# A change to a kernel

A Trainium2 kernel in raw Bass. Each change is traced through the code before it is run; then its result is given, and at the end why.

## The inputs

From the reference program:

~~~python
kernel_name = 'mk_metaformer_d1_conv_nhwc128_r4_95fa12'
_drawn_inputs = setup_inputs
def setup_inputs(seed: int=0):
    np.random.seed(seed)
    _w = jnp.asarray
    def _rec_inputs():
        import jax
        import jax.numpy as jnp
        _gk = jax.random.key(seed)
        x = -0.000125 + 0.9999 * jax.random.normal(jax.random.fold_in(_gk, 1), (16, 32, 32, 32), jnp.float32)
        return x
    x = _rec_inputs()
    def _L0_conv_setup():
        import jax, jax.numpy as jnp
        import numpy as np
        N, C, H, W = (16, 32, 32, 32)
        key = jax.random.key(seed)
        ks = jax.random.split(key, 11)
        u = lambda k, shape: jax.random.uniform(k, shape, jnp.float32, 0.1, 0.9)
        return {'x': jax.random.normal(ks[0], (N, C, H, W), jnp.float32), 'Wq': jax.random.normal(ks[1], (C, C), jnp.float32) / np.float32(np.sqrt(C)), 'Wk': jax.random.normal(ks[2], (C, C), jnp.float32) / np.float32(np.sqrt(C)), 'Wv': jax.random.normal(ks[3], (C, C), jnp.float32) / np.float32(np.sqrt(C)), 'rq': u(ks[4], (C, H, H)), 'rk': u(ks[5], (C, H, H)), 'rv': u(ks[6], (C, H, H)), 'Gq': u(ks[7], (1,)), 'Gk': u(ks[8], (1,)), 'Gv1': u(ks[9], (1,)), 'Gv2': u(ks[10], (1,))}
    _L0_conv_all = _L0_conv_setup()
    _L0_conv_in = {k: v for k, v in _L0_conv_all.items() if k in ('Wq', 'Wk', 'Wv', 'rq', 'rk', 'rv', 'Gq', 'Gk', 'Gv1', 'Gv2')}
    del _L0_conv_all
    def _L0_ffn_setup():
        import jax, jax.numpy as jnp
        import numpy as np
        BN_EPS = 1e-05
        key = jax.random.key(seed)
        k1, k2, k3 = jax.random.split(key, 3)
        B, T, I, H = (16, 512, 32, 32)
        x = jax.random.normal(k1, (B, T, I), dtype=jnp.float32)
        W = jax.random.normal(k2, (H, I), dtype=jnp.float32) * (1.0 / np.sqrt(I))
        V = jnp.linalg.qr(jax.random.normal(k3, (H, H), dtype=jnp.float32))[0]
        gamma = jnp.ones((H,), dtype=jnp.float32)
        beta = jnp.zeros((H,), dtype=jnp.float32)
        return {'x': x, 'W': W, 'V': V, 'gamma': gamma, 'beta': beta}
    _L0_ffn_all = _L0_ffn_setup()
    _L0_ffn_in = {k: v for k, v in _L0_ffn_all.items() if k in ('W', 'V', 'gamma', 'beta')}
    del _L0_ffn_all
    return {'x': x, 'L0_conv_Wq': _L0_conv_in['Wq'], 'L0_conv_Wk': _L0_conv_in['Wk'], 'L0_conv_Wv': _L0_conv_in['Wv'], 'L0_conv_rq': _L0_conv_in['rq'], 'L0_conv_rk': _L0_conv_in['rk'], 'L0_conv_rv': _L0_conv_in['rv'], 'L0_conv_Gq': _L0_conv_in['Gq'], 'L0_conv_Gk': _L0_conv_in['Gk'], 'L0_conv_Gv1': _L0_conv_in['Gv1'], 'L0_conv_Gv2': _L0_conv_in['Gv2'], 'L0_ffn_W': _L0_ffn_in['W'], 'L0_ffn_V': _L0_ffn_in['V'], 'L0_ffn_gamma': _L0_ffn_in['gamma'], 'L0_ffn_beta': _L0_ffn_in['beta']}
def setup_inputs(seed=0):
    import zlib
    import numpy as np
    out = dict(_drawn_inputs(seed))
    spreads = {'L0_ffn_gamma': (1.0, 0.6), 'L0_ffn_beta': (0.0, 0.456)}
    factors = {'L0_conv_rq': 3.801, 'L0_conv_rk': 6.431}
    for name, (base, spread) in spreads.items():
        noise = np.random.default_rng([zlib.crc32(name.encode()), seed]).standard_normal(out[name].shape)
        drawn = base * np.exp(spread * noise) if base else spread * noise
        out[name] = jnp.asarray(drawn.astype(out[name].dtype))
    for name, factor in factors.items():
        out[name] = (out[name] * factor).astype(out[name].dtype)
    return out
~~~

## The kernel

This version passes the check below. Parts that the changes do not touch are left out, as marked.

~~~python
from contextlib import ExitStack
import concourse.bass as bass
from concourse import mybir
P = 128
G = 4
Q = 4
C = 32
COLS = Q * C * C
IMG = C * C
BANK = 512
ROWS = 4
STREAMS = 4
SEG = C // STREAMS
GROUPS = SEG // ROWS
UNITS = 2 * Q
HALF = C // 2
PIECES4 = C // ROWS
CHUNKS = 4
RUN = 2
WARM = 9
ROUNDS = WARM + SEG
SEGMENTS = C * STREAMS
LN_PARTS = [(0, 0, 16), (0, 16, 16), (1, 0, 32), (2, 0, 32), (3, 0, 32)]
ON_DVE = [(0, 3), (1, 1), (1, 3), (2, 1), (2, 3)]
PIECES = [(0, 4), (4, 2), (6, 2)]
STORES = [(0, 0, 4), (2, 4, 4)]
AGREE = 2.0 ** -18
LN1_EPS = 1e-6
LN2_EPS = 1e-5
BN_EPS = 1e-5
ALU = mybir.AluOpType
ACT = mybir.ActivationFunctionType
# ... lines 33 to 35 left out
AX_X = mybir.AxisListType.X
def metaformer_kernel(nc, x, Wq, Wk, Wv, rq, rk, rv, Gq, Gk, Gv1, Gv2, W, V, gamma, beta, out):
# ... lines 38 to 40 left out
    with ExitStack() as ctx:
        def sb(name, shape, dt=F32):
            return ctx.enter_context(nc.sbuf_tensor(name, shape, dt))
        def sem(name):
            return ctx.enter_context(nc.semaphore(name))
# ... lines 46 to 67 left out
        first_sums = att_tile[:, 0:Q * BANK].rearrange("p (q i j) -> p q i j", q=Q, i=HALF)
# ... lines 69 to 71 left out
        wx_q = att_tile[:, :].rearrange("p (i q c) -> p i q c", i=C, q=Q)
# ... lines 73 to 76 left out
        square = sb("square", [P, 2, IMG])
# ... lines 78 to 91 left out
        nought = sb("nought", [P, C])
        ones = sb("ones", [P, 1])
        blank = sb("blank", [P, BANK], BF16)
        bn = sb("bn", [P, UNITS, 6])
        bnv = sb("bnv", [P, 8])
        std, scl, shift = (bnv[:, k:k + 1] for k in range(5, 8))
        from_half = sb("from_half", [P, 2])
# ... lines 99 to 101 left out
        bn_eps = sb("bn_eps", [P, 1])
# ... lines 103 to 107 left out
        ps = ctx.enter_context(nc.psum_tensor("ps", [P, 8, BANK], F32))
# ... lines 109 to 113 left out
        u_product u_half rel_product rel_ready score_a score_b_low score_b_high score_sum score_max score_shifted
        score_exp weight_sum weight_recip weights weights_dve wsum_product early_product early_ready value_product value_ready
        relv_product relv_ready first_sums x2_added x2_ready t_sum t_mean t_centred t_squared t_sum2 t_std t_rstd t_norm
        t_turned wx_product wx_ready bn_part bn_group  bn_mean bn_mean_s bn_off bn_spread
        bn_var bn_std bn_rstd bn_scale bn_shift half_product first_beta first_shift seeded_act
        warm_zero warmed seeded preact state turned_back added_dve added_pool stored
        diff_d diff_sum agreed agree_count flag
        f_marked f_start f_seeded f_preact f_state f_turned""".split()
        S = {n: sem(n) for n in names}
        block = ctx.enter_context(nc.Block())
        def bank(k):
            return ps[:, k, :]
        def group(g):
            return slice(C * g, C * (g + 1))
        SCORE_A, SCORE_B = 2, 0
        SIDE = [6, 7]
        R_BANK = 0
        EARLY_BANKS = [0, 1, 6, 7]
        EARLY = len(EARLY_BANKS)
        WSUM_BANK = [0, 4]
        WX_BANK = [2, 3]
        def wait_y(eng, q):
            if q in (1, 2):
                eng.wait_ge(S["y_ready_pool"], q)
            else:
                eng.wait_ge(S["y_ready_dve"], {0: 2, 3: 3}[q])
        def in_pairs(t):
            return t.rearrange("p (b jp i t) -> p b i jp t", b=2, i=HALF, t=RUN)
        def by_pairs(t):
            return t.rearrange("p i (jp t) -> p i jp t", t=RUN)
        def recip_of(n):
            return soft[:, 1, n // 2, HALF * (n % 2):HALF * (n % 2 + 1)].unsqueeze(2).unsqueeze(3).broadcast_to([P, HALF, C // RUN, RUN])
        def wait_weights(eng, n):
            eng.wait_ge(S["weights_dve" if n % 2 else "weights"], 2 * (n // 2 + 1))
        def unit(t, k):
            return t[:, k % Q, HALF * (k // Q):HALF * (k // Q + 1), :]
        def by_row(t, k):
            return t[:, HALF * (k // Q):HALF * (k // Q + 1), k % Q, :]
        def side_bank(n):
            return bank(SIDE[n % 2])
        def ln_scale(eng, n, done):
            q, row, k = LN_PARTS[n]
            eng.tensor_tensor(y[:, q, row:row + k, :], centred[:, q, row:row + k, :],
                              stat[:, 3, q, row:row + k].unsqueeze(2).broadcast_to([P, k, C]),
                              ALU.mult).then_inc(S[done], 1)
        def round_row(t):
            return (t - WARM) % SEG
        def side(t):
            return ((t - WARM) // SEG) % 2
        def state_out(t, r):
            if t >= WARM:
                return states[:, SEG * r + round_row(t), :, :]
            return warm[:, side(t), r, :, 1:C + 1]
        def state_in(t, r):
            if round_row(t) == 0:
                return start_state(side(t - 1), r)
            return state_out(t - 1, r)
        def start_state(k, r):
            if r == 0:
                return warm[:, k, STREAMS - 1, :, 0:C]
            return warm[:, k, r - 1, :, 1:C + 1]
        def order(t):
            moved = (t - WARM) // SEG - (-WARM) // SEG
            return [(moved + i) % STREAMS for i in range(STREAMS)]
        def count(t, r):
            return STREAMS * t + order(t).index(r) + 1
        STORED = 16 * len(STORES) * STREAMS
        FINAL_SIDE = side(WARM - 1)
        WARM_BANK = 0
        SEEDS = []
# ... lines 184 to 187 left out
        SEED_OF = [None] + [n for n, (t, k) in enumerate(SEEDS) for _ in range(k)]
        def rec_bank(t, r):
            return 2 * r + round_row(t) // ROWS
        def rec_slot(t, r):
            k = round_row(t) % ROWS
            return ps[:, rec_bank(t, r), P * k:P * (k + 1)]
        def seed_place(n, r):
            t, k = SEEDS[n]
            row, at = SEG * r + round_row(t), round_row(t) % ROWS
            return (bank(rec_bank(t, r))[:, P * at:P * (at + k)],
                    wx[:, row:row + k, :].rearrange("p i m -> p (i m)"))
        WARM_BANK = rec_bank(1, order(1)[-1])
        ACT_SEEDED = [(0, order(1)[-1])]
        DVE_SEEDED = [(n, r) for n in range(len(SEEDS)) for r in order(SEEDS[n][0]) if (n, r) not in ACT_SEEDED]
        def wait_seeded(eng, n, r):
            if (n, r) in ACT_SEEDED:
                eng.wait_ge(S["seeded_act"], ACT_SEEDED.index((n, r)) + 1)
            else:
                eng.wait_ge(S["seeded"], DVE_SEEDED.index((n, r)) + 1)
        def added_on_dve(n, r):
            return (n, order(WARM).index(r)) in ON_DVE
        ADDS = [(n, r) for n in range(len(PIECES)) for r in order(WARM)]
        def wait_added(eng, n, r):
            for own in (True, False):
                before = [k for k, a in enumerate([a for a in ADDS if added_on_dve(*a) == own]) if a[1] == r and a[0] <= n]
                if before:
                    eng.wait_ge(S["added_dve"] if own else S["added_pool"], before[-1] + 1)
        @block.sync
        def _(sp):
            def load_x(n):
                q, row, k = LN_PARTS[n]
                sp.dma_start(xin[:, q, row:row + k, :].rearrange("p i j -> p (i j)"),
                             x_dram[q][:, C * row:C * (row + k)]).then_inc(S[f"x_in{n}"], 16)
            def load_small(k, w, done):
                sp.dma_start(wsmall[:, k, :], bass.AP(w.tensor, 0, [[0, G], [C, C], [1, C]])).then_inc(S[done], 16)
            def load_gate(k, gate, done):
                sp.dma_start(gates[:, k:k + 1], bass.AP(gate.tensor, 0, [[0, P], [1, 1]])).then_inc(S[done], 16)
            def spread_y(q):
                sp.wait_ge(S["y_turned_act"], 2 * (q + 1))
                sp.wait_ge(S[f"spread_zero{q}"], 2 if q in (0, 3) else 1)
                for g in range(G):
                    sp.dma_start(spread4[group(g), q, g, :], turned_y[q][group(g), :]).then_inc(S[f"y_in{q}"], 16)
            def spread_att(n):
                wait_weights(sp, n)
                half, gs = n // 2, slice(2 * (n % 2), 2 * (n % 2) + 2)
                sp.wait_ge(S["score_b_high" if half else "score_a"], 1)
                sp.wait_ge(S["rel_product"], PIECES4 // 2 * (half + 1))
                for q in range(Q):
                    sp.dma_start(spread4[group(q), gs, q, BANK * half:BANK * (half + 1)],
                                 rel_tile[group(q), IMG * n:IMG * (n + 1)].rearrange("p (g k) -> p g k", g=2)
                                 ).then_inc(S[f"att_in{half}"], 16)
# ... lines 239 to 277 left out
        def turn_back(row, k, r):
            rows = slice(SEG * r + row, SEG * r + row + k)
            at = P * (SEG * r + row)
            return nc.vector.transpose(back[:, at:at + P * k].rearrange("p (q i j) -> p i q j", q=Q, i=k),
                                       states[:, rows, :, :])
        def add_back(eng, row, k, r):
            rows = slice(SEG * r + row, SEG * r + row + k)
            at = P * (SEG * r + row)
            return eng.tensor_tensor(result[:, :, rows, :], back[:, at:at + P * k].rearrange("p (q i j) -> p q i j", q=Q, i=k),
                                     x2[:, :, rows, :], ALU.add)
        @block.gpsimd
        def _(pool):
# ... lines 290 to 294 left out
            def ln_centre(n):
                q = LN_PARTS[n][0]
                pool.wait_ge(S["ln_sum"], n + 1)
                nc.gpsimd.tensor_scalar(stat[:, 1, q, :], stat[:, 0, q, :], 1.0 / C, None, ALU.mult).then_inc(S["ln_mean"], 1)
                pool.wait_ge(S["ln_mean"], q)
                nc.gpsimd.tensor_tensor(centred[:, q, :, :], xin[:, q, :, :], stat[:, 1, q, :].unsqueeze(2).broadcast_to([P, C, C]),
                                        ALU.subtract).then_inc(S["ln_centred"], 1)
# ... lines 302 to 310 left out
            nc.gpsimd.memset(w_bd[:, :, :], 0.0).then_inc(S["zeros"], 1)
            pool.wait_ge(S["zeros"], 1)
            pool.wait_ge(S["wv_set"], 1)
            for g in range(G):
                nc.gpsimd.tensor_copy(w_bd[group(g), :, group(g)], wturned[group(g), :, :]).then_inc(S["w_set"], 1)
            pool.wait_ge(S["w_set"], G)
            nc.gpsimd.memset(average[:, :, :], 0.0).then_inc(S["zeros"], 1)
            nc.gpsimd.memset(ln2_eps[:, :], LN2_EPS).then_inc(S["eps2_set"], 1)
            nc.gpsimd.memset(bn_eps[:, :], BN_EPS).then_inc(S["bn_eps_set"], 1)
            nc.gpsimd.memset(ones[:, :], 1.0).then_inc(S["ones_set"], 1)
            nc.gpsimd.memset(blank[:, :], 0.0).then_inc(S["blank_set"], 1)
            nc.gpsimd.memset(warm[:, :, :, :, :], 0.0).then_inc(S["warm_zero"], 1)
            pool.wait_ge(S["zeros"], 2)
            for k in range(1 - G, G):
                nc.gpsimd.affine_select(out=average[:, :, :], in_=average[:, :, :], compare_op=ALU.not_equal,
                                        fill=1.0 / G, base=C * k, pattern=[[-C, G], [-1, C]],
                                        channel_multiplier=1).then_inc(S["average_set"], 1)
                pool.wait_ge(S["average_set"], k + G)
            def shift_scores(n):
                pool.wait_ge(S["score_max"], n + 1)
                nc.gpsimd.tensor_tensor(att_m[:, n, :, :], att_m[:, n, :, :],
                                        soft[:, 0, n, :].unsqueeze(2).broadcast_to([P, C, C]),
                                        ALU.subtract).then_inc(S["score_shifted"], 1)
            def weigh(n):
                pool.wait_ge(S["weight_recip"], n + 1)
                for g in range(2):
                    nc.gpsimd.tensor_tensor(turned_att[:, n, g, :, :, :], by_pairs(att[:, n, g, :, :]), recip_of(2 * n + g), ALU.mult
                                            ).then_inc(S["weights"], 1)
# ... lines 339 to 342 left out
            shift_scores(3)
            weigh(2)
            def sums_add(k):
                pool.wait_ge(S["first_sums"], k + 1)
                nc.gpsimd.tensor_tensor(unit(x2, k), first_sums[:, k, :, :], unit(x2, k), ALU.add).then_inc(S["x2_added"], 1)
            def centre(k):
                pool.wait_ge(S["t_sum"], k + 1)
                nc.gpsimd.tensor_scalar(stat2[:, 1, k, :], stat2[:, 0, k, :], 1.0 / C, None, ALU.mult).then_inc(S["t_mean"], 1)
                pool.wait_ge(S["t_mean"], k + 1)
                nc.gpsimd.tensor_tensor(unit(x2n, k), unit(x2, k), stat2[:, 1, k, :].unsqueeze(2).broadcast_to([P, HALF, C]),
                                        ALU.subtract).then_inc(S["t_centred"], 1)
            def scale(k):
                pool.wait_ge(S["t_rstd"], k + 1)
                pool.wait_ge(S["t_squared"], k + 1)
                nc.gpsimd.tensor_tensor(unit(x2n, k), unit(x2n, k), stat2[:, 3, k, :].unsqueeze(2).broadcast_to([P, HALF, C]),
                                        ALU.mult).then_inc(S["t_norm"], 1)
            sums_add(0)
            sums_add(1)
            sums_add(2)
            centre(0)
            sums_add(3)
            centre(1)
            centre(2)
            scale(0)
            centre(3)
            scale(1)
            scale(2)
            centre(4)
            scale(3)
            centre(5)
            centre(6)
            scale(4)
            centre(7)
            scale(5)
            scale(6)
            scale(7)
            for n, r in ADDS:
                if not added_on_dve(n, r):
                    pool.wait_ge(S["turned_back"], ADDS.index((n, r)) + 1)
                    add_back(nc.gpsimd, *PIECES[n], r).then_inc(S["added_pool"], 1)
        @block.scalar
        def _(act):
# ... lines 385 to 400 left out
            def ln_std(n):
                q, row, k = LN_PARTS[n]
                act.wait_ge(S["ln_sum2"], n + 1)
                act.wait_ge(S["eps1_set"], 1)
                nc.scalar.activation(stat[:, 3, q, row:row + k], stat[:, 2, q, row:row + k], ACT.Sqrt,
                                     bias=ln1_eps[:, :], scale=1.0 / C).then_inc(S["ln_std"], 1)
            def spread_out(k, at):
                act.wait_ge(S["gates_in"], 32)
                act.wait_ge(S["wqk_in"], 32)
                nc.scalar.activation(spread[group(k), :].rearrange("p (g c) -> p g c", g=G),
                                     wsmall[group(k), at, :].unsqueeze(1).broadcast_to([C, G, C]), ACT.Identity,
                                     scale=gates[group(k), k:k + 1]).then_inc(S["w_spread"], 1)
            def u_half(q, k):
                act.wait_ge(S["u_product"], 2 * q + k + 1)
                nc.scalar.copy(u_tile[:, IMG * q + BANK * k:IMG * q + BANK * (k + 1)], bank(SIDE[k])).then_inc(S["u_half"], 1)
            def rel_out(n):
                rows = slice(ROWS * (n % 4), ROWS * (n % 4 + 1))
                act.wait_ge(S["rel_product"], n + 1)
                nc.scalar.copy(rel[:, n // 4, :, rows, :], side_bank(n).rearrange("p (i g j) -> p g i j", i=ROWS, g=G)
                               ).then_inc(S["rel_ready"], 1)
            def score_exp(n):
                act.wait_ge(S["score_shifted"], n + 1)
                nc.scalar.activation(att_tile[:, IMG * n:IMG * (n + 1)], att_tile[:, IMG * n:IMG * (n + 1)], ACT.Exp
                                     ).then_inc(S["score_exp"], 1)
            def value_out(n):
                act.wait_ge(S["value_product"], n - EARLY + 1)
                nc.scalar.copy(v_tile[:, BANK * n:BANK * (n + 1)], bank(n)).then_inc(S["value_ready"], 1)
            def turn_y(q):
                wait_y(act, q)
                if q == 2:
                    act.wait_ge(S["r_product"], 1)
                if q == 3:
                    act.wait_ge(S["y_in0"], 16 * G)
                for b in range(2):
                    nc.scalar.copy(in_pairs(turned_y[q])[:, b], by_pairs(y[:, q, HALF * b:HALF * (b + 1), :])).then_inc(S["y_turned_act"], 1)
# ... lines 436 to 485 left out
            nc.scalar.preload_act_table(ACT.Sqrt)
            def sums_out(k):
                act.wait_ge(S["wsum_product"], 1)
                act.wait_ge(S["relv_ready"], 4)
                nc.scalar.copy(first_sums[:, k, :, :], ps[:, 0:4, :].rearrange("p b (j q i) -> p q i (b j)", q=Q, i=HALF)[:, k]
                               ).then_inc(S["first_sums"], 1)
            def t_square(k):
                act.wait_ge(S["t_centred"], k + 1)
                if k >= 2:
                    act.wait_ge(S["t_sum2"], k - 1)
                nc.scalar.activation(square[:, k % 2, 0:BANK].rearrange("p (i j) -> p i j", j=C),
                                     unit(x2n, k), ACT.Square).then_inc(S["t_squared"], 1)
            def t_std(k):
                act.wait_ge(S["t_sum2"], k + 1)
                act.wait_ge(S["eps2_set"], 1)
                nc.scalar.activation(stat2[:, 3, k, :], stat2[:, 2, k, :], ACT.Sqrt,
                                     bias=ln2_eps[:, :], scale=1.0 / C).then_inc(S["t_std"], 1)
            def wx_out(k):
                act.wait_ge(S["wx_product"], k + 1)
                if k >= UNITS - 2:
                    act.wait_ge(S["bn_part"], k + 1)
                nc.scalar.copy(by_row(wx_q, k), bank(WX_BANK[k % 2]).rearrange("p (i c) -> p i c", c=C)).then_inc(S["wx_ready"], 1)
            sums_out(0)
            sums_out(1)
            sums_out(2)
            sums_out(3)
            t_square(0)
            t_std(0)
            t_square(1)
            t_square(2)
            t_std(1)
            t_std(2)
            t_square(3)
            t_std(3)
            wx_out(0)
            t_square(4)
            t_std(4)
            t_square(5)
            t_square(6)
            wx_out(1)
            t_std(5)
            t_square(7)
            wx_out(2)
            t_std(6)
            wx_out(3)
            t_std(7)
            wx_out(4)
            wx_out(5)
            wx_out(6)
            wx_out(7)
            act.wait_ge(S["bn_var"], 1)
            act.wait_ge(S["bn_eps_set"], 1)
            nc.scalar.activation(std, ps[:, 7, 1:2], ACT.Sqrt, bias=bn_eps[:, :]).then_inc(S["bn_std"], 1)
            nc.scalar.activation(table_load[:, :], bn_eps[:, :], ACT.Sigmoid)
            act.wait_ge(S["bn_shift"], 1)
            def act_seeds(n):
                for m, r in ACT_SEEDED:
                    if m == n:
                        if rec_bank(SEEDS[n][0], r) == WARM_BANK:
                            act.wait_ge(S["warmed"], 1)
                        out, rows = seed_place(n, r)
                        nc.scalar.activation(out, rows, ACT.Identity, bias=shift, scale=scl
                                             ).then_inc(S["seeded_act"], 1)
# ... lines 549 to 572 left out
        def _(dve):
            nc.vector.memset(spread4[:, 0, 0:2, :], 0.0).then_inc(S["spread_zero0"], 1)
            def ln_sum(n):
                q, row, k = LN_PARTS[n]
                rows = slice(row, row + k)
                dve.wait_ge(S[f"x_in{n}"], 16)
                nc.vector.tensor_reduce(stat[:, 0, q, rows], xin[:, q, rows, :], AX_X, ALU.add).then_inc(S["ln_sum"], 1)
            def ln_centre(n):
                q, row, k = LN_PARTS[n]
                rows = slice(row, row + k)
                dve.wait_ge(S["ln_sum"], n + 1)
                nc.vector.scalar_tensor_tensor(out=centred[:, q, rows, :],
                                               in0=stat[:, 0, q, rows].unsqueeze(2).broadcast_to([P, k, C]), scalar=-1.0 / C,
                                               in1=xin[:, q, rows, :], op0=ALU.mult, op1=ALU.add).then_inc(S["ln_centred_dve"], 1)
            def ln_sum2(n):
                q, row, k = LN_PARTS[n]
                dve.wait_ge(S["ln_squared"], n + 1)
                nc.vector.tensor_reduce(stat[:, 2, q, row:row + k],
                                        square[:, n % 2, 0:C * k].rearrange("p (i j) -> p i j", j=C),
                                        AX_X, ALU.add).then_inc(S["ln_sum2"], 1)
            def ln_rstd(n):
                q, row, k = LN_PARTS[n]
                dve.wait_ge(S["ln_std"], n + 1)
                nc.vector.reciprocal(stat[:, 3, q, row:row + k], stat[:, 3, q, row:row + k]).then_inc(S["ln_rstd"], 1)
            def ln_out(n):
                dve.wait_ge(S["ln_rstd"], n + 1)
                ln_scale(nc.vector, n, "y_ready_dve")
# ... lines 600 to 622 left out
            def early_out(n):
                dve.wait_ge(S["early_product"], n + 1)
                nc.vector.tensor_copy(v_tile[:, BANK * n:BANK * (n + 1)], bank(EARLY_BANKS[n])).then_inc(S["early_ready"], 1)
# ... lines 626 to 641 left out
            def score_max(n):
                dve.wait_ge(S["score_sum"], n + 1)
                nc.vector.tensor_reduce(soft[:, 0, n, :], att_m[:, n, :, :], AX_X, ALU.max).then_inc(S["score_max"], 1)
            def weight_sum(n):
                dve.wait_ge(S["score_exp"], n + 1)
                nc.vector.tensor_reduce(soft[:, 1, n, :], att_m[:, n, :, :], AX_X, ALU.add).then_inc(S["weight_sum"], 1)
                dve.wait_ge(S["weight_sum"], n + 1)
                nc.vector.reciprocal(soft[:, 1, n, :], soft[:, 1, n, :]).then_inc(S["weight_recip"], 1)
            def relv_out(n):
                rows = slice(ROWS * n, ROWS * (n + 1))
                dve.wait_ge(S["relv_product"], n + 1)
                nc.vector.tensor_tensor(x2[:, :, rows, :], bank(4 + n % 4).rearrange("p (i q j) -> p q i j", i=ROWS, q=Q),
                                        xin[:, :, rows, :], ALU.add).then_inc(S["relv_ready"], 1)
            def weigh(n):
                dve.wait_ge(S["weight_recip"], n + 1)
                for g in range(2):
                    nc.vector.tensor_tensor(turned_att[:, n, g, :, :, :], by_pairs(att[:, n, g, :, :]), recip_of(2 * n + g), ALU.mult
                                            ).then_inc(S["weights_dve"], 1)
# ... lines 660 to 673 left out
            for n in range(PIECES4 // 2):
                relv_out(n)
            def residual(k):
                q = k % Q
                dve.wait_ge(S["relv_ready"], PIECES4)
                dve.wait_ge(S["wsum_product"], 2)
                first = WSUM_BANK[1]
                nc.vector.tensor_tensor(unit(x2, k),
                                        ps[:, first:first + 4, :].rearrange("p b (j q i) -> p q i (b j)", q=Q, i=HALF)[:, q],
                                        unit(x2, k), ALU.add).then_inc(S["x2_ready"], 1)
            def t_sum(k):
                if k < Q:
                    dve.wait_ge(S["x2_added"], k + 1)
                else:
                    dve.wait_ge(S["x2_ready"], k + 1 - Q)
                nc.vector.tensor_reduce(stat2[:, 0, k, :], unit(x2, k), AX_X, ALU.add).then_inc(S["t_sum"], 1)
            def t_sum2(k):
                dve.wait_ge(S["t_squared"], k + 1)
                nc.vector.tensor_reduce(stat2[:, 2, k, :], square[:, k % 2, 0:BANK].rearrange("p (m j) -> p m j", j=C),
                                        AX_X, ALU.add).then_inc(S["t_sum2"], 1)
            def t_rstd(k):
                dve.wait_ge(S["t_std"], k + 1)
                nc.vector.reciprocal(stat2[:, 3, k, :], stat2[:, 3, k, :]).then_inc(S["t_rstd"], 1)
            def t_turn(k):
                dve.wait_ge(S["t_norm"], k + 1)
                nc.vector.transpose(by_row(tokens, k), unit(x2n, k)).then_inc(S["t_turned"], 1)
            def bn_part(k):
                if k < UNITS - 2:
                    dve.wait_ge(S["wx_ready"], k + 1)
                    nc.vector.bn_stats(bn[:, k, :], by_row(wx_q, k)).then_inc(S["bn_part"], 1)
                else:
                    dve.wait_ge(S["wx_product"], k + 1)
                    nc.vector.bn_stats(bn[:, k, :], bank(WX_BANK[k % 2])).then_inc(S["bn_part"], 1)
            relv_out(4)
            relv_out(5)
            t_sum(0)
            relv_out(6)
            t_sum(1)
            relv_out(7)
            t_sum(2)
            t_sum2(0)
            t_sum(3)
            t_rstd(0)
            t_sum2(1)
            t_turn(0)
            t_sum2(2)
            t_rstd(1)
            residual(4)
            t_rstd(2)
            t_sum(4)
            t_sum2(3)
            residual(5)
            t_rstd(3)
            t_sum(5)
            t_turn(1)
            residual(6)
            t_sum2(4)
            t_sum(6)
            residual(7)
            t_rstd(4)
            t_sum(7)
            t_turn(2)
            t_sum2(5)
            t_turn(3)
            t_turn(4)
            t_rstd(5)
            t_sum2(6)
            bn_part(0)
            t_sum2(7)
            bn_part(1)
            t_rstd(6)
            bn_part(2)
            t_rstd(7)
            t_turn(5)
            bn_part(3)
            t_turn(6)
            bn_part(4)
            t_turn(7)
            bn_part(5)
            bn_part(6)
            bn_part(7)
            gmean, gvar, off, spr, negmean = (bnv[:, k:k + 1] for k in range(5))
            dve.wait_ge(S["bn_part"], UNITS)
            nc.vector.bn_aggr(bnv[:, 0:2], bn[:, :, :]).then_inc(S["bn_group"], 1)
            dve.wait_ge(S["bn_mean"], 1)
            nc.vector.tensor_tensor(off, gmean, ps[:, 7, 0:1], ALU.subtract).then_inc(S["bn_off"], 1)
            nc.vector.tensor_scalar(negmean, ps[:, 7, 0:1], -1.0, None, ALU.mult).then_inc(S["bn_mean_s"], 1)
            dve.wait_ge(S["bn_off"], 1)
            nc.vector.scalar_tensor_tensor(out=spr, in0=off, scalar=off, in1=gvar, op0=ALU.mult,
                                           op1=ALU.add).then_inc(S["bn_spread"], 1)
            dve.wait_ge(S["bn_std"], 1)
            dve.wait_ge(S["affine_in"], 32)
            nc.vector.reciprocal(std, std).then_inc(S["bn_rstd"], 1)
            dve.wait_ge(S["bn_rstd"], 1)
            nc.vector.tensor_tensor(scl, std, affine[:, 0:1], ALU.mult).then_inc(S["bn_scale"], 1)
            dve.wait_ge(S["bn_scale"], 1)
            dve.wait_ge(S["bn_mean_s"], 1)
            dve.wait_ge(S["first_beta"], 1)
            nc.vector.scalar_tensor_tensor(out=first_shift, in0=scl, scalar=negmean, in1=first_beta, op0=ALU.mult,
                                           op1=ALU.add).then_inc(S["first_shift"], 1)
            nc.vector.scalar_tensor_tensor(out=shift, in0=scl, scalar=negmean, in1=affine[:, 1:2], op0=ALU.mult,
                                           op1=ALU.add).then_inc(S["bn_shift"], 1)
            dve.wait_ge(S["bn_shift"], 1)
            def seed(n, r):
                out, rows = seed_place(n, r)
                return nc.vector.tensor_scalar(out, rows, scl, shift, ALU.mult, ALU.add)
            def seeds(n):
                for r in [r for m, r in DVE_SEEDED if m == n]:
                    if n == 0 and rec_bank(1, r) == WARM_BANK:
                        dve.wait_ge(S["warmed"], 1)
                    if n >= 2:
                        dve.wait_ge(S["state"], count(SEEDS[n - 1][0] - 1, r))
                    seed(n, r).then_inc(S["seeded"], 1)
# ... lines 787 to 813 left out
            with dve.If(repeat == 1):
                PASS = SEG * STREAMS
# ... lines 816 to 831 left out
        def _(pe):
# ... lines 833 to 837 left out
            def keep_warm(k, n):
                for _ in range(n):
                    ins = nc.tensor.matmul(bank(k), xin[:, 0, 0:4, :].rearrange("p i j -> p (i j)"),
                                           xin[:, 0, 0:16, :].rearrange("p i j -> p (i j)"),
                                           start=True, stop=True)
                return ins
            def relative_factor():
                pe.wait_ge(S["w_spread"], 2)
                pe.wait_ge(S["r_in_s"], 16 * 2)
                for k in range(2):
                    ins = nc.tensor.matmul(bank(R_BANK + k), spread[:, :], r_in[:, BANK * k:BANK * (k + 1)],
                                           start=True, stop=True)
                ins.then_inc(S["r_product"], 1)
# ... lines 851 to 861 left out
            def score(half, j, q):
                first = SCORE_B if half else SCORE_A
                at = G * HALF * (j % 8)
                return nc.tensor.matmul(ps[group(q), first + j // 8, at:at + G * HALF].rearrange("p (g i) -> p g i", g=G),
                                        u[:, q, :, j], y_bd[:, q, :, half, j // RUN, :, j % RUN],
                                        start=True, stop=True)
            def scores(half, js):
                for j in js:
                    for q in range(Q):
                        ins = score(half, j, q)
                return ins
# ... lines 873 to 881 left out
            def project_values(n, at, done):
                for k in range(ROWS):
                    j = ROWS * n + k
                    for q in range(Q):
                        ins = nc.tensor.matmul(bank(at)[group(q), P * k:P * (k + 1)], y[:, q, :, j],
                                               w_bd[:, 0, :], start=True, stop=True)
                ins.then_inc(S[done], 1)
# ... lines 889 to 900 left out
            def weighted_sums(half):
                first = WSUM_BANK[half]
                for j in range(C):
                    if half and j % 8 == 0:
                        pe.wait_ge(S["relv_ready"], 5 + j // 8)
                    at = Q * HALF * (j % 8)
                    for g in range(G):
                        ins = nc.tensor.matmul(ps[group(g), first + j // 8, at:at + Q * HALF].rearrange("p (q i) -> p q i", q=Q),
                                               v_t[:, j, g, :], att_bd[:, g, :, half, j // RUN, :, j % RUN],
                                               start=True, stop=True)
                ins.then_inc(S["wsum_product"], 1)
            def project_wx(k):
                pe.wait_ge(S["t_turned"], k + 1)
                if k < 2:
                    pe.wait_ge(S["x2_added"], Q)
                else:
                    pe.wait_ge(S["wx_ready"], k - 1)
                nc.tensor.matmul(bank(WX_BANK[k % 2]), w_bd[:, 1, :], by_row(tokens, k),
                                 start=True, stop=True).then_inc(S["wx_product"], 1)
            pe.wait_ge(S["x_in0"], 16)
            keep_warm(2, 4)
# ... lines 922 to 960 left out
            weighted_sums(1)
            def blank_banks(ks):
                for k in ks:
                    ins = nc.tensor.matmul(bank(k), blank[:, 0:P], blank[:, :], start=True, stop=True)
                return ins
            pe.wait_ge(S["blank_set"], 1)
            pe.wait_ge(S["x2_added"], Q)
            blank_banks([0, 1] + [WARM_BANK] * 8)
            project_wx(0)
            blank_banks([WARM_BANK] * 4)
            project_wx(1)
            pe.wait_ge(S["x2_ready"], Q)
            blank_banks([4, 5, 6, 7] + [WARM_BANK] * 6)
            project_wx(2)
            blank_banks([WARM_BANK] * 2)
# ... lines 976 to 980 left out
            blank_banks([WARM_BANK] * 6)
            pe.wait_ge(S["bn_group"], 1)
            avg = average[:, :, :].rearrange("p g c -> p (g c)")
            nc.tensor.matmul(ps[:, 7, 0:1], avg, bnv[:, 0:1], start=False, stop=True,
                             skip_group_check=True).then_inc(S["bn_mean"], 1)
            blank_banks([WARM_BANK] * 2)
            pe.wait_ge(S["bn_spread"], 1)
            nc.tensor.matmul(ps[:, 7, 1:2], avg, bnv[:, 3:4], start=False, stop=True,
                             skip_group_check=True).then_inc(S["bn_var"], 1)
            blank_banks([WARM_BANK] * 8).then_inc(S["warmed"], 1)
            for t in range(1, ROUNDS):
                for r in order(t):
# ... lines 993 to 996 left out
                    nc.tensor.matmul(rec_slot(t, r), w_bd[:, 2, :], state_in(t, r), start=False, stop=True,
                                     skip_group_check=True).then_inc(S["preact"], 1)
            pe.wait_ge(S["agreed"], 1)
            nc.tensor.matmul(ps[0:1, 0, 0:1], agreed[:, :], ones[:, :], start=True, stop=True).then_inc(S["agree_count"], 1)
            pe.wait_ge(S["flag"], 1)
            repeat = pe.value_load(repeat_flag[0:1, 0:1], min_val=0, max_val=1)
# ... lines 1003 to 1016 left out
_INS = ["x", "L0_conv_Wq", "L0_conv_Wk", "L0_conv_Wv", "L0_conv_rq", "L0_conv_rk", "L0_conv_rv", "L0_conv_Gq",
        "L0_conv_Gk", "L0_conv_Gv1", "L0_conv_Gv2", "L0_ffn_W", "L0_ffn_V", "L0_ffn_gamma", "L0_ffn_beta"]
_OUTS = [((16, 32, 32, 32), "float32")]
def kernel(**inputs):
# ... lines 1021 to 1026 left out
    for name in _INS:
        a = _np.ascontiguousarray(inputs[name])
        arrays[f"in_{name}_dram"] = a
        args.append(nc.dram_tensor(f"in_{name}_dram", a.shape, _mybir.dt.from_np(a.dtype), kind="ExternalInput").ap())
    for i, (shape, dtype) in enumerate(_OUTS):
        dt = _mybir.dt.from_np(_np.dtype(dtype))
        args.append(nc.dram_tensor(f"out_{i}_dram", shape, dt, kind="ExternalOutput").ap())
# ... lines 1034 to 1038 left out
~~~

## The check

Each version is built for the chip and then run in the instruction-level simulator with its race detector on. The run must end, and the outputs must be finite and agree with the reference within bounds. A version can fail by a data race, a semaphore race, a deadlock, NaN or inf, wrong values, a read of memory that it has not written, or a refusal by the build. The simulator fills memory that was never written with NaN and refuses most reads of bytes that still belong to an earlier tile.

## Change 1, to the kernel above

~~~diff
--- before.py
+++ after.py
@@ -92,7 +92,15 @@
         nought = sb("nought", [P, C])
         ones = sb("ones", [P, 1])
         blank = sb("blank", [P, BANK], BF16)
-        bn = sb("bn", [P, UNITS, 6])
+        bn = sb("bn", [P, UNITS - Q, 6])
+        sums = sb("sums", [P, 2, Q])
+        folded = sb("folded", [P, 2, 2])
+        folded2 = sb("folded2", [P, 2])
+        pivot = sb("pivot", [P, 3])
+        negpivot, off_first, off_first_sq = (pivot[:, n:n + 1] for n in range(3))
+        halves = sb("halves", [P, 2, 2])
+        off = sb("off", [P, 2])
+        off_sq = sb("off_sq", [P, 2])
         bnv = sb("bnv", [P, 8])
         std, scl, shift = (bnv[:, k:k + 1] for k in range(5, 8))
         from_half = sb("from_half", [P, 2])
@@ -114,7 +122,7 @@
         u_product u_half rel_product rel_ready score_a score_b_low score_b_high score_sum score_max score_shifted
         score_exp weight_sum weight_recip weights weights_dve wsum_product early_product early_ready value_product value_ready
         relv_product relv_ready first_sums x2_added x2_ready t_sum t_mean t_centred t_squared t_sum2 t_std t_rstd t_norm
-        t_turned wx_product wx_ready bn_part bn_group  bn_mean bn_mean_s bn_off bn_spread
+        t_turned wx_product wx_ready bn_pivot wx_squared bn_folded bn_folded2 bn_off_first bn_off_sq bn_first bn_part bn_group  bn_mean bn_mean_s bn_off bn_spread
         bn_var bn_std bn_rstd bn_scale bn_shift half_product first_beta first_shift seeded_act
         warm_zero warmed seeded preact state turned_back added_dve added_pool stored
         diff_d diff_sum agreed agree_count flag
@@ -131,6 +139,8 @@
         EARLY_BANKS = [0, 1, 6, 7]
         EARLY = len(EARLY_BANKS)
         WSUM_BANK = [0, 4]
+        SUMS_POOL = [2, 3]
+        SUMS_DVE = [k for k in range(UNITS) if k not in SUMS_POOL]
         WX_BANK = [2, 3]
         def wait_y(eng, q):
             if q in (1, 2):
@@ -149,6 +159,11 @@
             return t[:, k % Q, HALF * (k // Q):HALF * (k // Q + 1), :]
         def by_row(t, k):
             return t[:, HALF * (k // Q):HALF * (k // Q + 1), k % Q, :]
+        def wait_x2(eng, k):
+            if k in SUMS_POOL:
+                eng.wait_ge(S["x2_added"], SUMS_POOL.index(k) + 1)
+            else:
+                eng.wait_ge(S["x2_ready"], SUMS_DVE.index(k) + 1)
         def side_bank(n):
             return bank(SIDE[n % 2])
         def ln_scale(eng, n, done):
@@ -323,7 +338,7 @@
             pool.wait_ge(S["zeros"], 2)
             for k in range(1 - G, G):
                 nc.gpsimd.affine_select(out=average[:, :, :], in_=average[:, :, :], compare_op=ALU.not_equal,
-                                        fill=1.0 / G, base=C * k, pattern=[[-C, G], [-1, C]],
+                                        fill=0.5 / G, base=C * k, pattern=[[-C, G], [-1, C]],
                                         channel_multiplier=1).then_inc(S["average_set"], 1)
                 pool.wait_ge(S["average_set"], k + G)
             def shift_scores(n):
@@ -343,7 +358,7 @@
             shift_scores(3)
             weigh(2)
             def sums_add(k):
-                pool.wait_ge(S["first_sums"], k + 1)
+                pool.wait_ge(S["first_sums"], SUMS_POOL.index(k) + 1)
                 nc.gpsimd.tensor_tensor(unit(x2, k), first_sums[:, k, :, :], unit(x2, k), ALU.add).then_inc(S["x2_added"], 1)
             def centre(k):
                 pool.wait_ge(S["t_sum"], k + 1)
@@ -356,26 +371,37 @@
                 pool.wait_ge(S["t_squared"], k + 1)
                 nc.gpsimd.tensor_tensor(unit(x2n, k), unit(x2n, k), stat2[:, 3, k, :].unsqueeze(2).broadcast_to([P, HALF, C]),
                                         ALU.mult).then_inc(S["t_norm"], 1)
-            sums_add(0)
-            sums_add(1)
+            centre(0)
             sums_add(2)
-            centre(0)
+            centre(1)
             sums_add(3)
-            centre(1)
             centre(2)
+            centre(3)
             scale(0)
-            centre(3)
             scale(1)
             scale(2)
+            scale(3)
             centre(4)
-            scale(3)
             centre(5)
             centre(6)
+            centre(7)
             scale(4)
-            centre(7)
             scale(5)
             scale(6)
             scale(7)
+            pool.wait_ge(S["wx_squared"], Q)
+            pool.wait_ge(S["bn_pivot"], 1)
+            nc.gpsimd.tensor_tensor(folded[:, :, :], sums[:, :, 0:2], sums[:, :, 2:4], ALU.add).then_inc(S["bn_folded"], 1)
+            pool.wait_ge(S["bn_folded"], 1)
+            nc.gpsimd.tensor_tensor(folded2[:, :], folded[:, :, 0], folded[:, :, 1], ALU.add).then_inc(S["bn_folded2"], 1)
+            pool.wait_ge(S["bn_folded2"], 1)
+            nc.gpsimd.tensor_scalar(off_first, folded2[:, 0:1], 1.0 / (Q * BANK), negpivot, ALU.mult, ALU.add).then_inc(S["bn_off_first"], 1)
+            nc.gpsimd.tensor_scalar(halves[:, 0, 0:1], folded2[:, 0:1], 1.0 / (Q * BANK), None, ALU.mult).then_inc(S["bn_first"], 1)
+            pool.wait_ge(S["bn_off_first"], 1)
+            nc.gpsimd.tensor_tensor(off_first_sq, off_first, off_first, ALU.mult).then_inc(S["bn_off_sq"], 1)
+            pool.wait_ge(S["bn_off_sq"], 1)
+            nc.gpsimd.tensor_scalar(halves[:, 0, 1:2], folded2[:, 1:2], 1.0 / (Q * BANK), off_first_sq, ALU.mult, ALU.subtract
+                                    ).then_inc(S["bn_first"], 1)
             for n, r in ADDS:
                 if not added_on_dve(n, r):
                     pool.wait_ge(S["turned_back"], ADDS.index((n, r)) + 1)
@@ -486,6 +512,7 @@
             nc.scalar.preload_act_table(ACT.Sqrt)
             def sums_out(k):
                 act.wait_ge(S["wsum_product"], 1)
+                act.wait_ge(S["x2_ready"], Q - len(SUMS_POOL))
                 act.wait_ge(S["relv_ready"], 4)
                 nc.scalar.copy(first_sums[:, k, :, :], ps[:, 0:4, :].rearrange("p b (j q i) -> p q i (b j)", q=Q, i=HALF)[:, k]
                                ).then_inc(S["first_sums"], 1)
@@ -503,10 +530,20 @@
             def wx_out(k):
                 act.wait_ge(S["wx_product"], k + 1)
                 if k >= UNITS - 2:
-                    act.wait_ge(S["bn_part"], k + 1)
-                nc.scalar.copy(by_row(wx_q, k), bank(WX_BANK[k % 2]).rearrange("p (i c) -> p i c", c=C)).then_inc(S["wx_ready"], 1)
-            sums_out(0)
-            sums_out(1)
+                    act.wait_ge(S["bn_part"], k + 1 - Q)
+                if k < Q:
+                    nc.scalar.activation(by_row(wx_q, k), bank(WX_BANK[k % 2]).rearrange("p (i c) -> p i c", c=C), ACT.Copy,
+                                         accum_out=sums[:, 0, k:k + 1]).then_inc(S["wx_ready"], 1)
+                else:
+                    nc.scalar.copy(by_row(wx_q, k), bank(WX_BANK[k % 2]).rearrange("p (i c) -> p i c", c=C)
+                                   ).then_inc(S["wx_ready"], 1)
+            def bn_square(k):
+                act.wait_ge(S["bn_pivot"], 1)
+                act.wait_ge(S["wx_ready"], k + 1)
+                if k >= 2:
+                    act.wait_ge(S["wx_squared"], k - 1)
+                nc.scalar.activation(square[:, k % 2, BANK:2 * BANK].rearrange("p (i c) -> p i c", c=C), by_row(wx_q, k),
+                                     ACT.Square, bias=negpivot, accum_out=sums[:, 1, k:k + 1]).then_inc(S["wx_squared"], 1)
             sums_out(2)
             sums_out(3)
             t_square(0)
@@ -514,28 +551,32 @@
             t_square(1)
             t_square(2)
             t_std(1)
+            t_square(3)
             t_std(2)
-            t_square(3)
             t_std(3)
             wx_out(0)
             t_square(4)
+            wx_out(1)
+            t_square(5)
             t_std(4)
-            t_square(5)
             t_square(6)
-            wx_out(1)
+            bn_square(0)
             t_std(5)
             t_square(7)
             wx_out(2)
+            bn_square(1)
             t_std(6)
             wx_out(3)
+            bn_square(2)
             t_std(7)
             wx_out(4)
+            bn_square(3)
             wx_out(5)
             wx_out(6)
             wx_out(7)
             act.wait_ge(S["bn_var"], 1)
             act.wait_ge(S["bn_eps_set"], 1)
-            nc.scalar.activation(std, ps[:, 7, 1:2], ACT.Sqrt, bias=bn_eps[:, :]).then_inc(S["bn_std"], 1)
+            nc.scalar.activation(std, ps[:, 6, 0:1], ACT.Sqrt, bias=bn_eps[:, :]).then_inc(S["bn_std"], 1)
             nc.scalar.activation(table_load[:, :], bn_eps[:, :], ACT.Sigmoid)
             act.wait_ge(S["bn_shift"], 1)
             def act_seeds(n):
@@ -674,18 +715,15 @@
             for n in range(PIECES4 // 2):
                 relv_out(n)
             def residual(k):
-                q = k % Q
-                dve.wait_ge(S["relv_ready"], PIECES4)
-                dve.wait_ge(S["wsum_product"], 2)
-                first = WSUM_BANK[1]
+                half, q = k // Q, k % Q
+                dve.wait_ge(S["relv_ready"], 4 * (half + 1))
+                dve.wait_ge(S["wsum_product"], half + 1)
+                first = WSUM_BANK[half]
                 nc.vector.tensor_tensor(unit(x2, k),
                                         ps[:, first:first + 4, :].rearrange("p b (j q i) -> p q i (b j)", q=Q, i=HALF)[:, q],
                                         unit(x2, k), ALU.add).then_inc(S["x2_ready"], 1)
             def t_sum(k):
-                if k < Q:
-                    dve.wait_ge(S["x2_added"], k + 1)
-                else:
-                    dve.wait_ge(S["x2_ready"], k + 1 - Q)
+                wait_x2(dve, k)
                 nc.vector.tensor_reduce(stat2[:, 0, k, :], unit(x2, k), AX_X, ALU.add).then_inc(S["t_sum"], 1)
             def t_sum2(k):
                 dve.wait_ge(S["t_squared"], k + 1)
@@ -697,70 +735,71 @@
             def t_turn(k):
                 dve.wait_ge(S["t_norm"], k + 1)
                 nc.vector.transpose(by_row(tokens, k), unit(x2n, k)).then_inc(S["t_turned"], 1)
+            def neg_mean(k):
+                dve.wait_ge(S["wx_ready"], k + 1)
+                nc.vector.tensor_scalar(negpivot, sums[:, 0, k:k + 1], -1.0 / BANK, None, ALU.mult).then_inc(S["bn_pivot"], 1)
             def bn_part(k):
                 if k < UNITS - 2:
                     dve.wait_ge(S["wx_ready"], k + 1)
-                    nc.vector.bn_stats(bn[:, k, :], by_row(wx_q, k)).then_inc(S["bn_part"], 1)
+                    nc.vector.bn_stats(bn[:, k - Q, :], by_row(wx_q, k)).then_inc(S["bn_part"], 1)
                 else:
                     dve.wait_ge(S["wx_product"], k + 1)
-                    nc.vector.bn_stats(bn[:, k, :], bank(WX_BANK[k % 2])).then_inc(S["bn_part"], 1)
+                    nc.vector.bn_stats(bn[:, k - Q, :], bank(WX_BANK[k % 2])).then_inc(S["bn_part"], 1)
+            residual(0)
+            residual(1)
+            t_sum(0)
             relv_out(4)
+            t_sum(1)
             relv_out(5)
-            t_sum(0)
-            relv_out(6)
-            t_sum(1)
-            relv_out(7)
             t_sum(2)
             t_sum2(0)
+            relv_out(6)
             t_sum(3)
+            relv_out(7)
+            t_sum2(1)
             t_rstd(0)
-            t_sum2(1)
-            t_turn(0)
             t_sum2(2)
             t_rstd(1)
+            t_sum2(3)
+            t_turn(0)
+            t_rstd(2)
+            t_turn(1)
             residual(4)
-            t_rstd(2)
+            t_rstd(3)
+            residual(5)
             t_sum(4)
-            t_sum2(3)
-            residual(5)
-            t_rstd(3)
+            residual(6)
             t_sum(5)
-            t_turn(1)
-            residual(6)
+            residual(7)
+            t_sum(6)
             t_sum2(4)
-            t_sum(6)
-            residual(7)
+            t_sum(7)
             t_rstd(4)
-            t_sum(7)
+            neg_mean(0)
             t_turn(2)
             t_sum2(5)
             t_turn(3)
+            t_sum2(6)
             t_turn(4)
             t_rstd(5)
-            t_sum2(6)
-            bn_part(0)
+            t_rstd(6)
             t_sum2(7)
-            bn_part(1)
-            t_rstd(6)
-            bn_part(2)
+            t_turn(5)
             t_rstd(7)
-            t_turn(5)
-            bn_part(3)
             t_turn(6)
             bn_part(4)
             t_turn(7)
             bn_part(5)
             bn_part(6)
             bn_part(7)
-            gmean, gvar, off, spr, negmean = (bnv[:, k:k + 1] for k in range(5))
-            dve.wait_ge(S["bn_part"], UNITS)
-            nc.vector.bn_aggr(bnv[:, 0:2], bn[:, :, :]).then_inc(S["bn_group"], 1)
+            negmean = bnv[:, 4:5]
+            dve.wait_ge(S["bn_part"], UNITS - Q)
+            nc.vector.bn_aggr(halves[:, 1, :], bn[:, :, :]).then_inc(S["bn_group"], 1)
             dve.wait_ge(S["bn_mean"], 1)
-            nc.vector.tensor_tensor(off, gmean, ps[:, 7, 0:1], ALU.subtract).then_inc(S["bn_off"], 1)
+            nc.vector.tensor_tensor(off[:, :], halves[:, :, 0], ps[:, 7, 0:1].broadcast_to([P, 2]), ALU.subtract).then_inc(S["bn_off"], 1)
             nc.vector.tensor_scalar(negmean, ps[:, 7, 0:1], -1.0, None, ALU.mult).then_inc(S["bn_mean_s"], 1)
             dve.wait_ge(S["bn_off"], 1)
-            nc.vector.scalar_tensor_tensor(out=spr, in0=off, scalar=off, in1=gvar, op0=ALU.mult,
-                                           op1=ALU.add).then_inc(S["bn_spread"], 1)
+            nc.vector.tensor_tensor(off_sq[:, :], off[:, :], off[:, :], ALU.mult).then_inc(S["bn_spread"], 1)
             dve.wait_ge(S["bn_std"], 1)
             dve.wait_ge(S["affine_in"], 32)
             nc.vector.reciprocal(std, std).then_inc(S["bn_rstd"], 1)
@@ -912,7 +951,7 @@
             def project_wx(k):
                 pe.wait_ge(S["t_turned"], k + 1)
                 if k < 2:
-                    pe.wait_ge(S["x2_added"], Q)
+                    wait_x2(pe, Q - 1)
                 else:
                     pe.wait_ge(S["wx_ready"], k - 1)
                 nc.tensor.matmul(bank(WX_BANK[k % 2]), w_bd[:, 1, :], by_row(tokens, k),
@@ -964,12 +1003,13 @@
                     ins = nc.tensor.matmul(bank(k), blank[:, 0:P], blank[:, :], start=True, stop=True)
                 return ins
             pe.wait_ge(S["blank_set"], 1)
-            pe.wait_ge(S["x2_added"], Q)
+            for n in range(Q):
+                wait_x2(pe, n)
             blank_banks([0, 1] + [WARM_BANK] * 8)
             project_wx(0)
             blank_banks([WARM_BANK] * 4)
             project_wx(1)
-            pe.wait_ge(S["x2_ready"], Q)
+            wait_x2(pe, UNITS - 1)
             blank_banks([4, 5, 6, 7] + [WARM_BANK] * 6)
             project_wx(2)
             blank_banks([WARM_BANK] * 2)
@@ -981,12 +1021,17 @@
             blank_banks([WARM_BANK] * 6)
             pe.wait_ge(S["bn_group"], 1)
             avg = average[:, :, :].rearrange("p g c -> p (g c)")
-            nc.tensor.matmul(ps[:, 7, 0:1], avg, bnv[:, 0:1], start=False, stop=True,
-                             skip_group_check=True).then_inc(S["bn_mean"], 1)
-            blank_banks([WARM_BANK] * 2)
+            pe.wait_ge(S["bn_first"], 2)
+            for h in range(2):
+                ins = nc.tensor.matmul(ps[:, 7, 0:1], avg, halves[:, h, 0:1], start=False, stop=True, skip_group_check=True)
+            ins.then_inc(S["bn_mean"], 1)
+            for h in range(2):
+                nc.tensor.matmul(ps[:, 6, 0:1], avg, halves[:, h, 1:2], start=False, stop=True, skip_group_check=True)
+            blank_banks([WARM_BANK])
             pe.wait_ge(S["bn_spread"], 1)
-            nc.tensor.matmul(ps[:, 7, 1:2], avg, bnv[:, 3:4], start=False, stop=True,
-                             skip_group_check=True).then_inc(S["bn_var"], 1)
+            for h in range(2):
+                ins = nc.tensor.matmul(ps[:, 6, 0:1], avg, off_sq[:, h:h + 1], start=False, stop=True, skip_group_check=True)
+            ins.then_inc(S["bn_var"], 1)
             blank_banks([WARM_BANK] * 8).then_inc(S["warmed"], 1)
             for t in range(1, ROUNDS):
                 for r in order(t):
~~~

### Trace

1. The diff, hunk by hunk.
- Buffers: `bn` shrinks to 4 entries; `sums`, `folded`, `folded2`, `pivot`, `halves`, `off`, `off_sq` are new.
- Seven semaphores are added: `bn_pivot wx_squared bn_folded bn_folded2 bn_off_first bn_off_sq bn_first`.
- `SUMS_POOL`, `SUMS_DVE` and `wait_x2` split the first-half residual between Pool (units 2, 3) and DVE (0, 1).
- `average` is filled with `0.5 / G`.
- Pool: `sums_add` index, new order, a tail that folds statistics.
- ACT: `sums_out` gains a wait, `wx_out` gains `accum_out`, `bn_square` is new, new order, `std` reads bank 6.
- DVE: `residual` for both halves, `neg_mean`, new order, `bn_aggr` into `halves`, two-column `off`.
- PE: `wait_x2` replaces counts; mean in bank 7, variance in bank 6, two matmuls each.

2. Counts of `wait_x2`. `SUMS_DVE` is [0,1,4,5,6,7]. DVE issues `residual` 0, 1, 4, 5, 6, 7, so unit 7 is `x2_ready` 6. Pool issues `sums_add` 2, 3, giving `x2_added` 1, 2. `sums_add(2)` waits for `first_sums` 1 and ACT issues `sums_out(2)` first. The counts agree with issue order.

3. Banks 0 to 3 in the first half. `residual(0)` and `residual(1)` read them after `wsum_product` 1. Can ACT collide there? The Trainium skill's PSUM page warns that even two readers in one bank and quadrant collide. `sums_out` has `act.wait_ge(S["x2_ready"], Q - len(SUMS_POOL))`, value 2, so ACT starts after both DVE reads. `weighted_sums(1)` writes banks 4 to 7. The PE's blanking of banks 0 and 1 follows `for n in range(Q): wait_x2(pe, n)`, covering both DVE reads and, through `x2_added` 2, both ACT reads. `project_wx(0)` writes bank 2 later on that queue. Closed.

4. Does the residual have its inputs? `relv_out(0..3)` fills x2 rows 0 to 15, and `residual(0)` waits `relv_ready` 4. Units 4 to 7 wait for 8 and `wsum_product` 2. Pool's units are covered by ACT's `relv_ready` 4, then `first_sums`.

5. Could the earlier `residual(0)` stop the PE before the first weighted sum? DVE holds back `relv_out(4)` until `wsum_product` 1. Relative-value products 4 to 7 reuse banks 4 to 7, needing only `relv_out` 0 to 3, which run earlier. `weighted_sums(1)` needs `relv_ready` 5 to 8, after the first product. The lines 922 to 960 that order the PE are left out; no printed line needs `relv_ready` 5 before the first sum.

6. The new order, by hand, first half. DVE `t_sum(0)` then releases Pool `centre(0)`; `sums_add(2)` releases `t_sum(2)`; Pool's `centre(1)` needs `t_sum` 2, issued before `t_sum(2)`. `t_sum2(0)` needs `t_square(0)`, which follows the two `sums_out`. `t_sum(3)` needs `sums_add(3)`. `t_sum2(2)` needs `centre(2)` (t_sum 3) and `t_std(1)` needs `t_sum2` 2. `t_square(3)` needs `centre(3)` (t_sum 4) and `t_sum2` 2. `t_turn(0)` needs `scale(0)`, hence `t_rstd` 1. `t_turn(1)` needs `t_rstd` 2, two lines after `t_sum2(2)`'s predecessor. No cycle.

7. Second half. ACT stops at `wx_out(0)` for `wx_product` 1; PE needs `t_turned` 1 and x2 units 0 to 3, all already issued. `t_square(4)` needs `centre(4)`, which follows `scale(3)` (`t_rstd` 4) and `t_sum` 5. DVE reaches `t_sum(4)`, `t_sum(5)`, `t_sum(6)` before waiting in `t_sum2(4)`. `wx_out(1)` needs `t_turn(1)`, issued before `residual(4)`. `t_std(4)` needs `t_sum2` 5, then `t_rstd(4)` passes.

8. `neg_mean(0)` waits `wx_ready` 1 and releases `bn_square(0)`, before `t_std(5)` on ACT. `t_rstd(5)` stands after `neg_mean(0)`, `t_sum2(5)`, `t_sum2(6)`; `t_sum2(6)` needs `t_square(6)`, issued before `bn_square(0)`. `t_rstd(6)` needs `t_std(6)`, behind `wx_out(2)`, which needs `t_turned` 3: `t_turn(2)` is earlier. `t_rstd(7)` needs `t_std(7)`, behind `wx_out(3)`, which needs `t_turned` 4: also earlier. `bn_part(4)` needs `wx_out(4)` and `t_turn(4)`, earlier. Last trips: `bn_part(6)` makes `bn_part` 3, and `wx_out(6)` waits 6 + 1 - 4 = 3; `wx_out(7)` waits 4. This also keeps ACT and DVE off one bank. No deadlock appears. The five project calls between the printed blanks (976 to 980) are left out.

9. `square` sharing. `t_square` uses columns 0:512, `bn_square` 512:1024 of each slot. Slots repeat at k and k+2, with `wx_squared` k-1. Layer norm 1 used full slots, long before. No overlap among printed users.

10. `wx_out(0)` overwrites att_tile 0:2048, the bytes of `first_sums`. Pool's reads of `first_sums` 2, 3 are behind `x2_added` 2, which PE awaits before `project_wx(0)`. Closed by `wait_x2(pe, Q - 1)`.

11. Statistics of the first half. `sums[:, 0, k]` and `sums[:, 1, k]` for k 0 to 3 are written by `accum_out`, the accumulator output that the Trainium skill's ScalarE page allows for an ACTIVATE. Pool waits `wx_squared` 4; each square waited for its `wx_ready`, so all eight columns are written. `negpivot` is guarded by `bn_pivot`. Folding gives sums over 4 * 512 = 2048 = `Q * BANK`. `off_first` = mean - pivot, and the variance is E[(x-p)^2] - off_first^2: correct. Each Pool step waits on its producer. Operands are all SBUF, so the bar on PSUM for Pool does not apply.

12. Join. `bn_aggr` writes `halves[:, 1, :]`; Pool writes `halves[:, 0, :]` with two `bn_first` increments. PE waits `bn_group` 1 and `bn_first` 2, so each column is written first. Mean: 0.125 times the sum over 4 groups and 2 halves is right. Variance: the same average of var plus off^2, right. The DVE `off` reads one PSUM operand, broadcast, after `bn_mean`.

13. Accumulation state. Is bank 6 column 0 zero before `start=False`? `blank_banks([4, 5, 6, 7] ...)` writes zeros with start over all 512 columns, after `x2_ready` 6. Both banks' bits are set, so the four variance matmuls and two mean matmuls add onto zero. PE's variance writes go to bank 6 while DVE reads bank 7: no collision. `order(1)` is [1,2,3,0], so `WARM_BANK` is 0, separate from both.

14. Who next touches bank 6? It is also a recurrence bank of stream 3. DVE seeds follow `bn_shift`, which follows `bn_std`, the ACT read of `ps[:, 6, 0:1]` after `bn_var`. Ordered.

15. Names and space. `gmean`, `gvar`, `spr` vanish with their users; `negmean` is redefined, and `off` resolves to the new tensor. Growth is a few dozen bytes less the 96 saved in `bn`. Buffers aliased in left-out lines cannot be checked; `tokens` was already written by `t_turn(0)` ahead of DVE's wait for the second weighted sum.

16. Weighing. No fault was found in the printed lines. The riskiest new access is the DVE reading banks 0 to 3 beside ACT, closed by `act.wait_ge(S["x2_ready"], Q - len(SUMS_POOL))`; next is bank 6 accumulation, closed by the blanking. The forecast is a pass, with left-out aliases as the residual risk.

Verdict before the run: it passes the check (chance of passing: 82 in 100).

### Result

The version passed the check. It also gave the right result on a Trainium2 chip.

## Why change 1 passed

A near version failed with a data race:

~~~text
PsumBankConflict: PSUM bank conflict (core 0): Activation READ(ps) and the earlier DVE READ(ps) both use PSUM bank 0, partitions 0-31, and nothing orders them: the earlier instruction is DVE instruction #53 and engine Activation is only synchronized with DVE instructions through #52.
Prior Instruction I-925 : DVE TensorTensor wait:S[wsum_product]>=1 out=[dt.float32@u_tile_set:[[4096, 128], [1, 512]]] in=[dt.float32@ps_set:[[4096, 128], [1, 16], [64, 32]], dt.float32@u_tile_set:[[4096, 128], [1, 512]]] op=AluOpType.add  update:S[x2_ready]++1
[cut]
~~~

From that version to this one:

~~~diff
--- before.py
+++ after.py
@@ -372,8 +372,8 @@
                 nc.gpsimd.tensor_tensor(unit(x2n, k), unit(x2n, k), stat2[:, 3, k, :].unsqueeze(2).broadcast_to([P, HALF, C]),
                                         ALU.mult).then_inc(S["t_norm"], 1)
+            centre(0)
             sums_add(2)
-            centre(0)
+            centre(1)
             sums_add(3)
-            centre(1)
             centre(2)
             centre(3)
@@ -513,4 +513,5 @@
             def sums_out(k):
                 act.wait_ge(S["wsum_product"], 1)
+                act.wait_ge(S["x2_ready"], Q - len(SUMS_POOL))
                 act.wait_ge(S["relv_ready"], 4)
                 nc.scalar.copy(first_sums[:, k, :, :], ps[:, 0:4, :].rearrange("p b (j q i) -> p q i (b j)", q=Q, i=HALF)[:, k]
@@ -539,4 +540,5 @@
             def bn_square(k):
                 act.wait_ge(S["bn_pivot"], 1)
+                act.wait_ge(S["wx_ready"], k + 1)
                 if k >= 2:
                     act.wait_ge(S["wx_squared"], k - 1)
@@ -745,6 +747,6 @@
                     nc.vector.bn_stats(bn[:, k - Q, :], bank(WX_BANK[k % 2])).then_inc(S["bn_part"], 1)
             residual(0)
+            residual(1)
             t_sum(0)
-            residual(1)
             relv_out(4)
             t_sum(1)
~~~

The place most easily broken is PSUM banks 0 to 3 in the first half. In the kernel before the change only ACT's `sums_out` drained them, and `residual` read banks 4 to 7. Now `residual(0)` and `residual(1)` read the same banks on DVE after `wsum_product` 1, the event that also releases ACT.

`act.wait_ge(S["x2_ready"], Q - len(SUMS_POOL))` waits for 4 - 2 = 2. DVE's first two `x2_ready` increments come from units 0 and 1, so both reads have finished before ACT starts.

The near version lacked that line. Its message shows an ACT read of bank 0 against DVE instruction #53, a TensorTensor that waits `wsum_product` and increments `x2_ready`. ACT was ordered only through #52. That is likely `relv_out(3)`, reached through `act.wait_ge(S["relv_ready"], 4)`, with #53 likely `residual(0)`, the next DVE instruction. The unit is not named.

The rule is in the message and on the Trainium skill's PSUM page: two engines may not be in one bank and quadrant together, read against read included. PE's later writes are held by `for n in range(Q): wait_x2(pe, n)`. This version also gave the right result on a chip; no chip run of the near version is shown.

The trace in hindsight. The forecast was right. Step 3 decided it: it asked about ACT beside DVE in banks 0 to 3 and closed it with the line that the near version lacked.

Three details are false.
- Step 1, "variance in bank 6, two matmuls each": two loops of two make four variance matmuls, as step 13 counts.
- Step 10, "overwrites att_tile 0:2048": `wx_out(0)` writes 16 runs of 32, 512 elements within that range; its ordering argument still holds.
- Step 15, "a few dozen bytes": the new tensors hold 100 bytes per partition against 96 saved.

Step 5's claim on products 4 to 7 rested on left-out lines, as did the aliases in step 15. The pass settles both doubts for this run.

To carry over. When part of a PSUM drain moves to a second engine, check that the engines' reads of one bank and quadrant are ordered, as here by a count covering every moved read, since a shared wait on the producing matmul orders neither reader against the other.
